# A change to a kernel

A Trainium2 kernel in Tile for eight cores. Each change is traced through the code before it is run; then its result is given, and at the end why.

## The inputs

From the reference program:

~~~python
kernel_name = 'mk_flamingo_gated_d1_seqx_r8_03339c'
~~~

The reference program's inputs, by name, type and shape, before any split over the cores:

~~~text
x: bfloat16 [4, 256, 128]
ctx_768: bfloat16 [4, 512, 96]
g_xattn: bfloat16 [1]
g_ffn: bfloat16 [1]
L0_xattn_Wq: bfloat16 [128, 128]
L0_xattn_bq: bfloat16 [128]
L0_xattn_Wk: bfloat16 [96, 128]
L0_xattn_bk: bfloat16 [128]
L0_xattn_Wv: bfloat16 [96, 128]
L0_xattn_bv: bfloat16 [128]
L0_ffn_norm1_w: bfloat16 [128]
L0_ffn_norm2_w: bfloat16 [128]
L0_ffn_wq: bfloat16 [128, 128]
L0_ffn_wk: bfloat16 [128, 128]
L0_ffn_wv: bfloat16 [128, 128]
L0_ffn_wo: bfloat16 [128, 128]
L0_ffn_router_w: bfloat16 [128, 8]
L0_ffn_sh_gate: bfloat16 [128, 256]
L0_ffn_sh_up: bfloat16 [128, 256]
L0_ffn_sh_down: bfloat16 [256, 128]
L0_ffn_e_gate: bfloat16 [8, 128, 256]
L0_ffn_e_up: bfloat16 [8, 128, 256]
L0_ffn_e_down: bfloat16 [8, 256, 128]
~~~

## The kernel

This version passes the check below. Parts that the changes do not touch are left out, as marked.

~~~python
import concourse.bass as bass
from concourse import mybir
from concourse.masks import make_identity
BF = mybir.dt.bfloat16
F32 = mybir.dt.float32
ALU = mybir.AluOpType
ACTF = mybir.ActivationFunctionType
AX = mybir.AxisListType
ENG = mybir.EngineType
LNEXP = "natural_log_exp_and_others"
SILU = "silu_and_others"
Z_LO, Z_HI = 1e-24, 1e30
NEED = 18 * 1024
EPS_HI, EPS_LO = 0.01129150390625, 2.2172927856445312e-05
def input_shard_spec():
    pair = ("core_a", "core_b")
    return {"x": (pair, None, None), "ctx_768": (pair, None, None)}
def kernel(tc, ins, outs):
    nc = tc.nc
    out = outs[0]
    x, ctx = ins["x"], ins["ctx_768"]
    W = {k[3:]: v for k, v in ins.items() if k.startswith("L0_")}
    with tc.sbuf_pool(name="sb", bufs=1) as sb, tc.psum_pool(name="ps", bufs=7) as ps, tc.psum_pool(name="pd", bufs=1) as pd:
        def psum(shape, dt=F32):
            return ps.tile(shape, dt, name="pst", tag="ps")
        def T(shape, dt, name):
            return sb.tile(shape, dt, name=name)
        def load(name, shape, src, eng=nc.sync):
            t = T(shape, BF, name)
            eng.dma_start(out=t[:], in_=src)
            return t
        def col(name, w, eng=nc.gpsimd):
            return load(name, [128, 1], w.rearrange("(p o) -> p o", o=1), eng)
        def row(w):
            return w.rearrange("(o p) -> o p", o=1)
        with tc.manual_schedule(engines={ENG.Pool, ENG.SP, ENG.DVE, ENG.Activation}):
# ... lines 37 to 84 left out
            nc.vector.memset(cn[:], 0.0)
            onec = T([128, 1], BF, "onec")
            nc.vector.memset(onec[:], 1.0)
        half = nc.partition_id() % 2
        def wt(kind, e):
            if e == 0:
                return (shg[:], shu[:], shd[:])[kind]
            return (eg[:, e - 1, :], eu[:, e - 1, :], ed[:, e - 1])[kind]
        def ln_exp(name, src, bias, n, scale=1.0, TT=T):
            a = TT([128, n], F32, name + "_l")
            nc.scalar.activation(a[:], src, ACTF.Ln, bias=bias[:], scale=scale)
            r = TT([128, n], F32, name)
            e = nc.scalar.activation(r[:], a[:], ACTF.Exp, scale=-0.5)
            return r, e
        wqd = wqm[:].rearrange("p i r -> p (i r)")[:, 0:512].rearrange("p (i c) -> p i c", i=4)
        n1f = T([128, 1], F32, "n1f")
        n1q = T([128, 1], F32, "n1q")
        n2f = T([128, 1], F32, "n2f")
# ... lines 103 to 105 left out
        tgx = T([128, 1], F32, "tgx")
        tgf = T([128, 1], F32, "tgf")
        kT = T([128, 512], BF, "kT")
        qT = T([128, 256], BF, "qT")
        cT = T([96, 512], BF, "cT")
        def small_weights():
            nc.gpsimd.tensor_copy(n1f[:], n1[:])
            nc.gpsimd.tensor_scalar(n1q[:], n1[:], 8.0 ** -0.5, None, ALU.mult)
            nc.gpsimd.tensor_scalar(wks[:], wk[:], n1f[:], None, ALU.mult)
            for i in range(4):
                nc.gpsimd.tensor_scalar(wqd[:, i, :].rearrange("p (j r) -> p j r", r=32)[:, :, 8 * i:8 * i + 8],
                                        wq[:].rearrange("p (j r) -> p j r", r=32)[:, :, 8 * i:8 * i + 8], n1q[:], None, ALU.mult)
            nc.gpsimd.tensor_scalar(wvs[:], wv[:], n1f[:], None, ALU.mult)
        dm = pd.tile([128, 512], F32, name="dm")
        def warm(n, w=1):
            while n > 0:
                k = min(n, w)
                nc.tensor.matmul(dm[:, 0:128 * k], wz[:, 0:128], wz[:, 0:128 * k], start=True, stop=True)
                n -= k
        def tanh_exp(name, g):
            a = T([128, 1], F32, name + "_e")
            nc.scalar.activation(a[:], g[:], ACTF.Exp, scale=2.0)
            return a
        def tanh_col(name, a, dst):
            b = T([128, 1], F32, name + "_p")
            nc.vector.tensor_scalar(b[:], a[:], 1.0, None, ALU.add)
            c = T([128, 1], F32, name + "_r")
            nc.vector.reciprocal(c[:], b[:])
            nc.vector.tensor_scalar(dst[:], c[:], -2.0, 1.0, ALU.mult, ALU.add)
        def gather(res, cn):
            every = T([128, 8, 128], BF, "every")
            counts = T([128, 8, 2], BF, "counts")
            with tc.collective(replica_groups=[list(range(8))], shared_outs=[every[:], counts[:]], sems=1) as cc:
                (recv,) = cc.sems
                cc.remote_dma_broadcast_einops(counts[:], cn[:], remote_sem=recv, repeat="R p f -> S p R f")
                cc.remote_dma_broadcast_einops(every[:], res[:], remote_sem=recv, repeat="R p f -> S p R f")
                cc.wait_inc(recv, 32, acquire=[every[:], counts[:]])
            nc.sync.dma_start(out=out.rearrange("b (p t) d -> p b (t d)", t=2),
                              in_=every[:].rearrange("p (b t) f -> p b (t f)", t=2))
            return counts
        def fast():
            nc.tensor.matmul(dm[:, 0:128], wz[:, 0:128], wz[:, bass.ds(half * 128, 128)], start=True, stop=True)
            warm(12, 4)
            ctp = psum([96, 4, 128], BF)
            for c in range(4):
                nc.tensor.transpose(ctp[:, c, :], cs[:, c, :], ident[:])
            warm(2)
            st = T([128, 2, 6], F32, "st")
            mv = T([128, 2, 2], F32, "mv")
# ... lines 155 to 165 left out
            kp = [psum([128, 256]) for c in range(2)]
            def keys(c):
                nc.tensor.matmul(kp[c][:], Wk[:], cT[:, c * 256:(c + 1) * 256], start=True, stop=True)
            for c in range(2):
# ... lines 170 to 176 left out
            vp = psum([128, 4, 128])
            def values(c):
                nc.tensor.matmul(vp[:, c, :], cT[:, c * 128:(c + 1) * 128], Wv[:], start=True, stop=True)
            for t in range(2):
# ... lines 181 to 192 left out
            for c in range(2):
                nc.scalar.copy(kT[:, c * 256:(c + 1) * 256], kp[c][:])
            for c in range(4):
                values(c)
            nc.vector.tensor_scalar(qT[:, 0:128], qp[0][:], bq[:], 128.0 ** -0.5, ALU.add, ALU.mult)
            nc.vector.tensor_scalar(qT[:, 128:256], qp[1][:], bq[:], 128.0 ** -0.5, ALU.add, ALU.mult)
            nc.gpsimd.tensor_scalar(tgx[:], tg2[:], -2.0, 1.0, ALU.mult, ALU.add)
            nc.gpsimd.tensor_scalar(bvt[:], bvb[:], tgx[:], None, ALU.mult)
            small_weights()
            PT = T([128, 2, 4, 128], BF, "PT")
            ss = [psum([128, 4, 128]) for t in range(2)]
            for t in range(2):
                for c in range(4):
                    nc.tensor.matmul(ss[t][:, c, :], kT[:, c * 128:(c + 1) * 128], qT[:, t * 128:(t + 1) * 128], start=True, stop=True)
                nc.scalar.activation(PT[:, t], ss[t][:], ACTF.Exp)
            nc.vector.scalar_tensor_tensor(vx[:, :, 0:128], vp[:], tgx[:], bvt[:].rearrange("p (o d) -> p o d", o=1).to_broadcast([128, 4, 128]), ALU.mult, ALU.add)
            warm(4)
            os_ = [psum([128, 129]) for t in range(2)]
            for t in range(2):
                for c in range(4):
                    nc.tensor.matmul(os_[t][:], PT[:, t, c, :], vx[:, c, :], start=c == 0, stop=c == 3)
            warm(34, 2)
            tgfe = tanh_exp("tgf", gf)
            x2 = T([128, 2, 128], F32, "x2")
            zs = T([128, 18], F32, "zs")
            st2 = T([128, 2, 6], F32, "st2")
            mv2 = T([128, 2, 2], F32, "mv2")
            rs = [T([128, 1], F32, f"rs{t}") for t in range(2)]
            h = T([128, 2, 128], BF, "h")
            hT = T([128, 256], BF, "hT")
            r23 = [None, None]
            nc.vector.reciprocal(rs[0][:], os_[0][:, 128:129])
            nc.vector.scalar_tensor_tensor(x2[:, 0, :], os_[0][:, 0:128], rs[0][:], xs[:, 0, :], ALU.mult, ALU.add)
            nc.vector.reciprocal(rs[1][:], os_[1][:, 128:129])
            nc.vector.bn_stats(st2[:, 0, :], x2[:, 0, :])
            nc.vector.scalar_tensor_tensor(x2[:, 1, :], os_[1][:, 0:128], rs[1][:], xs[:, 1, :], ALU.mult, ALU.add)
            nc.vector.bn_aggr(mv2[:, 0, :], st2[:, 0, :])
            r23[0], _ = ln_exp("r23a", mv2[:, 0, 1:2], eps11, 1, scale=1.0 + 1e-6)
            nc.vector.bn_stats(st2[:, 1, :], x2[:, 1, :])
            nc.vector.tensor_copy(zs[:, 0:1], os_[0][:, 128:129])
            nc.vector.bn_aggr(mv2[:, 1, :], st2[:, 1, :])
            r23[1], _ = ln_exp("r23b", mv2[:, 1, 1:2], eps11, 1, scale=1.0 + 1e-6)
            htp = [psum([128, 128], BF) for t in range(2)]
            r2l = T([128, 2], F32, "r2_l")
            r2 = T([128, 2], F32, "r2")
            for t in range(2):
                nc.vector.tensor_scalar(h[:, t, :], x2[:, t, :], mv2[:, t, 0:1], r23[t][:], ALU.subtract, ALU.mult)
                nc.tensor.transpose(htp[t][:], h[:, t, :], ident[:])
                warm(5 if t == 0 else 3)
            nc.scalar.copy(hT[:, 0:128], htp[0][:])
            nc.scalar.activation(r2l[:], mv2[:, :, 1], ACTF.Ln, bias=eps5[:])
            nc.vector.tensor_copy(zs[:, 1:2], os_[1][:, 128:129])
            nc.vector.tensor_copy(hT[:, 128:256], htp[1][:])
            kps = [psum([128, 128]) for c in range(2)]
            vps = psum([128, 2, 128])
            qps = [psum([128, 2, 128]) for c in range(2)]
            kt = T([128, 256], BF, "kt")
            qt = T([128, 4, 128], BF, "qt")
            nc.tensor.matmul(kps[0][:], wks[:], hT[:, 0:128], start=True, stop=True)
            nc.tensor.matmul(vps[:, 0, :], hT[:, 0:128], wvs[:], start=True, stop=True)
            warm(1)
            nc.scalar.copy(kt[:, 0:128], kps[0][:])
            nc.scalar.activation(r2[:], r2l[:], ACTF.Exp, scale=-0.5)
            for i in range(4):
                nc.tensor.matmul(qps[i // 2][:, i % 2, :], wqd[:, i, :], hT[:, bass.ds(half * 128, 128)], start=True, stop=True)
            nc.tensor.matmul(kps[1][:], wks[:], hT[:, 128:256], start=True, stop=True)
            nc.tensor.matmul(vps[:, 1, :], hT[:, 128:256], wvs[:], start=True, stop=True)
            warm(5)
            nc.vector.tensor_copy(qt[:, 0:2, :], qps[0][:])
            nc.scalar.copy(qt[:, 2:4, :], qps[1][:])
            nc.vector.tensor_copy(kt[:, 128:256], kps[1][:])
            nc.vector.tensor_copy(vs[:, :, :, 0:8], vps[:].rearrange("p c (h d) -> p c h d", d=8))
            pt = T([128, 4, 2, 4, 128], BF, "pt")
            sc = {}
            def scores(j, c):
                s = psum([128, 4, 128])
                nc.tensor.matmul(s[:], kt[32 * j:32 * j + 32, c * 128:(c + 1) * 128], qt[32 * j:32 * j + 32], start=True, stop=True)
                sc[j, c] = s
            def exps(j, c):
                nc.scalar.activation(pt[:, j, c], sc[j, c][:], ACTF.Exp)
            cx = T([128, 16, 8], BF, "cx")
            cxT = [T([64, 128], BF, f"cxT{i}") for i in range(2)]
            def av(j):
                for i in range(4):
                    for c in range(2):
                        hd = 4 * j + i
                        nc.tensor.matmul(o[j // 2][:, hd % 8, :], pt[:, j, c, i, :], vs[:, c, hd, :], start=c == 0, stop=c == 1)
            def norm(hf, n=0):
                rz = T([128, 8, 1], F32, f"rz{hf}")
                nc.vector.reciprocal(rz[:], o[hf][:, :, 8:9])
                nc.vector.tensor_mul(cx[:, 8 * hf:8 * hf + 8, :], o[hf][:, :, 0:8], rz[:].to_broadcast([128, 8, 8]))
                cxp = psum([64, 128], BF)
                nc.tensor.transpose(cxp[:], cx[:, 8 * hf:8 * hf + 8, :].rearrange("p h d -> p (h d)"), ident[:])
                warm(n)
                nc.vector.tensor_copy(cxT[hf][:], cxp[:])
            x2o = T([128, 128], F32, "x2o")
            nc.gpsimd.tensor_copy(x2o[:], x2[:].rearrange("p t d -> p (t d)")[:, bass.ds(half * 128, 128)])
            mo = T([128, 2], F32, "mo")
            nc.gpsimd.tensor_copy(mo[:], mv2[:].rearrange("p t d -> p (t d)")[:, bass.ds(half * 2, 2)])
            ro = T([128, 1], F32, "ro")
            nc.gpsimd.tensor_copy(ro[:], r2[:, bass.ds(half, 1)])
            Xo = T([128, 128], F32, "Xo")
            nc.gpsimd.tensor_scalar(Xo[:], x2o[:], mo[:, 0:1], ro[:], ALU.subtract, ALU.mult)
            Xh = T([128, 128], BF, "Xh")
            nc.gpsimd.tensor_copy(Xh[:], Xo[:])
            Xl = T([128, 128], BF, "Xl")
            nc.gpsimd.tensor_tensor(Xl[:], Xo[:], Xh[:], ALU.subtract)
            tanh_col("tgf", tgfe, tgf)
            nc.vector.tensor_copy(n2f[:], n2[:])
            for i in (0, 2):
                s0 = psum([128, 2, 128])
                nc.tensor.matmul(s0[:], kt[0:32, 0:128], qt[0:32, i:i + 2, :], start=True, stop=True)
                nc.scalar.activation(pt[:, 0, 0, i:i + 2, :], s0[:], ACTF.Exp)
            scores(1, 0)
            scores(0, 1)
# ... lines 308 to 329 left out
            for k in range(2):
                nc.tensor.matmul(wop[:, 128:129], ones[:], epsr[:, k:k + 1], start=k == 0, stop=k == 1)
            nc.tensor.matmul(wop[:, 0:128], ident[:], Xh[:], start=True, stop=False)
            nc.tensor.matmul(wop[:, 0:128], ident[:], Xl[:], start=False, stop=False)
            warm(1)
            av(3)
            nc.tensor.matmul(wop[:, 0:128], cxT[0][:], wo[0:64, :], start=False, stop=False)
            warm(8)
            nc.vector.tensor_copy(zs[:, 2:10], o[0][:, :, 8])
            norm(1, 6)
            nc.vector.tensor_copy(zs[:, 10:18], o[1][:, :, 8])
            nc.tensor.matmul(wop[:, 0:128], cxT[1][:], wo2[:], start=False, stop=True)
            warm(15)
            X2 = wop[:, 0:128]
            sq = T([128, 129], F32, "sq")
            msq = T([128, 1], F32, "msq")
            nc.scalar.activation(sq[:], wop[:], ACTF.Square, accum_out=msq[:])
            r4l = T([128, 1], F32, "r4_l")
            r4 = T([128, 1], F32, "r4")
            nc.scalar.activation(r4l[:], msq[:], ACTF.Ln, scale=1.0 / 128)
            nc.scalar.activation(r4[:], r4l[:], ACTF.Exp, scale=-0.5)
            nc.scalar.preload_act_table_set(SILU)
            zl = T([128, 18], F32, "zl")
            nc.vector.tensor_scalar(zl[:], zs[:], Z_HI, None, ALU.is_le)
            zo = T([128, 18], F32, "zo")
            zc = T([128, 1], F32, "zc")
            nc.vector.scalar_tensor_tensor(zo[:], zs[:], Z_LO, zl[:], ALU.is_ge, ALU.mult, accum_out=zc[:])
            acc0 = T([128, 128], F32, "acc0")
            nc.vector.scalar_tensor_tensor(acc0[:], X2, tgf[:], x2o[:], ALU.mult, ALU.add)
            h2 = T([128, 128], BF, "h2")
            nc.vector.tensor_scalar(h2[:], X2, r4[:], None, ALU.mult)
            h2p = psum([128, 128], BF)
            nc.tensor.transpose(h2p[:], h2[:], ident[:])
            warm(6)
            h2T = T([128, 128], BF, "h2T")
            nc.vector.tensor_scalar(h2T[:], h2p[:], n2f[:], None, ALU.mult)
            nc.vector.tensor_copy(cn[:, 0:1], zc[:])
            lp = psum([128, 8])
            nc.tensor.matmul(lp[:], h2T[:], rw[:], start=True, stop=True)
            fin = psum([128, 128])
            def ffn_in(es, kind):
                n = len(es)
                g = psum([128, n, 2, 128])
                for k, e in enumerate(es):
                    for c in range(2):
                        nc.tensor.matmul(g[:, k, c, :], wt(kind, e)[:, c * 128:(c + 1) * 128], h2T[:], start=True, stop=True)
                return g
            def silu(es, g):
                sg = T([128, len(es), 2, 128], BF, f"sg{es[0]}")
                nc.scalar.activation(sg[:], g[:], ACTF.Silu)
                return sg
            def mul(es, sg, u):
                hd = T([128, len(es), 2, 128], BF, f"hd{es[0]}")
                nc.vector.tensor_mul(hd[:], u[:], sg[:])
                return hd
            def down(es, hd):
                yp = psum([128, len(es), 128])
                for k, e in enumerate(es):
                    for c in range(2):
                        nc.tensor.matmul(yp[:, k, :], hd[:, k, c, :], wt(2, e)[:, c, :], start=c == 0, stop=c == 1)
                return yp
            def scale(es, yp):
                ty = T([128, len(es), 128], BF, f"ty{es[0]}")
                for k, e in enumerate(es):
                    nc.scalar.activation(ty[:, k, :], yp[:, k, :], ACTF.Copy, scale=comb[:, e - 1:e])
                return ty
            def add(es, ty, first=False, last=False):
                for k in range(len(es)):
                    nc.tensor.matmul(fin[:], ident[:], ty[:, k, :], start=first and k == 0, stop=last and k == len(es) - 1)
            A, B, C, D, S = (1, 2), (3, 4), (5, 6), (7, 8), (0,)
            gS = ffn_in(S, 0)
            gA = ffn_in(A, 0)
            uA = ffn_in(A, 1)
            uS = ffn_in(S, 1)
            gB = ffn_in(B, 0)
            top = T([128, 8], F32, "top")
            nc.vector.max(top[:], lp[:])
            hm = T([128, 1], F32, "hm")
            nc.vector.tensor_scalar(hm[:], top[:, 0:1], -0.5, None, ALU.mult)
            sS = silu(S, gS)
            th = T([128, 8], F32, "th")
            nc.scalar.activation(th[:], top[:], ACTF.Tanh, bias=hm[:], scale=0.5)
            sA = silu(A, gA)
            uSs = T([128, 1, 2, 128], BF, "uSs")
            nc.scalar.copy(uSs[:], uS[:])
            sB = silu(B, gB)
            m1 = T([128, 8], F32, "m1")
            nc.vector.tensor_scalar(m1[:], lp[:], top[:, 0:1], None, ALU.is_ge)
            mk = T([128, 8], F32, "mk")
            nc.vector.tensor_scalar(mk[:], lp[:], top[:, 1:2], 0.5, ALU.is_ge, ALU.mult)
            sgn = T([128, 8], F32, "sgn")
            nc.gpsimd.tensor_sub(sgn[:], m1[:], mk[:])
            hS = T([128, 1, 2, 128], BF, "hd0")
            nc.gpsimd.tensor_mul(hS[:], uSs[:], sS[:])
            den = T([128, 8], F32, "den")
            nc.vector.tensor_scalar(den[:], th[:], -1.0, 1.0, ALU.mult, ALU.add)
            rden = T([128, 8], F32, "rden")
            nc.vector.reciprocal(rden[:], den[:])
            ex = T([128, 8], F32, "ex")
            Z = T([128, 1], F32, "Z")
            nc.vector.scalar_tensor_tensor(ex[:], th[:], 1.0, rden[:], ALU.add, ALU.mult, accum_out=Z[:])
            gC = ffn_in(C, 0)
            sC = silu(C, gC)
            uB = ffn_in(B, 1)
            gD = ffn_in(D, 0)
            hA = mul(A, sA, uA)
            dh = T([128, 1], F32, "dh")
            nc.vector.tensor_scalar(dh[:], ex[:, 1:2], -0.5, 0.5, ALU.mult, ALU.add)
            rZ = T([128, 1], F32, "rZ")
            nc.vector.reciprocal(rZ[:], Z[:])
            tw = T([128, 1], F32, "tw")
            nc.scalar.activation(tw[:], dh[:], ACTF.Tanh, scale=rZ[:])
            sD = silu(D, gD)
            yA = down(A, hA)
            uC = ffn_in(C, 1)
            hB = mul(B, sB, uB)
            comb = T([128, 8], F32, "comb")
            nc.vector.scalar_tensor_tensor(comb[:], sgn[:], tw[:], mk[:], ALU.mult, ALU.add)
            cg = T([128, 2], F32, "cg")
            nc.gpsimd.tensor_scalar(cg[:], comb[:, 6:8], tgf[:], None, ALU.mult)
            for c in range(2):
                nc.tensor.matmul(fin[:], hS[:, 0, c, :], shd[:, c, :], start=c == 0, stop=False)
            uD = ffn_in(D, 1)
            hC = mul(C, sC, uC)
            tA = scale(A, yA)
            yB = down(B, hB)
            tB = scale(B, yB)
            hD = T([128, 2, 2, 128], BF, "hd7")
            nc.vector.tensor_mul(hD[:, 0], uD[:, 0], sD[:, 0])
            add(A, tA)
            yC = down(C, hC)
            nc.vector.tensor_mul(hD[:, 1], uD[:, 1], sD[:, 1])
            y7 = psum([128, 128])
            for c in range(2):
                nc.tensor.matmul(y7[:], hD[:, 0, c, :], wt(2, 7)[:, c, :], start=c == 0, stop=c == 1)
            add(B, tB)
            tC = scale(C, yC)
            y8 = psum([128, 128])
            for c in range(2):
                nc.tensor.matmul(y8[:], hD[:, 1, c, :], wt(2, 8)[:, c, :], start=c == 0, stop=c == 1)
            add(C, tC, last=True)
            f7 = T([128, 128], F32, "f7")
            nc.vector.scalar_tensor_tensor(f7[:], y7[:], cg[:, 0:1], acc0[:], ALU.mult, ALU.add)
            f8 = T([128, 128], F32, "f8")
            nc.vector.scalar_tensor_tensor(f8[:], y8[:], cg[:, 1:2], f7[:], ALU.mult, ALU.add)
            nc.vector.scalar_tensor_tensor(res[:], fin[:], tgf[:], f8[:], ALU.mult, ALU.add)
        def slow():
            def T(shape, dt, name):
                return sb.tile(shape, dt, name="g_" + name)
            PT = T([128, 4, 256], BF, "PT")
            for t in range(2):
# ... lines 481 to 484 left out
                P = T([128, 512], BF, f"P{t}")
# ... lines 486 to 506 left out
            for t in range(2):
                nc.vector.tensor_scalar(h[:, t, :], x2[:, t, :], mv2[:, t, 0:1], r23[:, t:t + 1], ALU.subtract, ALU.mult)
                htp = psum([128, 128], BF)
                nc.tensor.transpose(htp[:], h[:, t, :], ident[:])
                nc.vector.tensor_copy(hT[:, t * 128:(t + 1) * 128], htp[:])
            kps = psum([128, 256])
            nc.tensor.matmul(kps[:], wks[:], hT[:], start=True, stop=True)
            qps = psum([128, 4, 128])
            for i in range(4):
                nc.tensor.matmul(qps[:, i, :], wqd[:, i, :], hT[:, bass.ds(half * 128, 128)], start=True, stop=True)
            vps = psum([128, 2, 128])
            for c in range(2):
                nc.tensor.matmul(vps[:, c, :], hT[:, c * 128:(c + 1) * 128], wvs[:], start=True, stop=True)
            kt = T([128, 256], BF, "kt")
            nc.scalar.copy(kt[:], kps[:])
            qt = T([128, 512], BF, "qt")
            nc.vector.tensor_copy(qt[:], qps[:].rearrange("p i q -> p (i q)"))
            nc.vector.tensor_copy(vs[:, :, :, 0:8], vps[:].rearrange("p c (h d) -> p c h d", d=8))
            x2o = T([128, 128], F32, "x2o")
            nc.gpsimd.tensor_copy(x2o[:], x2[:].rearrange("p t d -> p (t d)")[:, bass.ds(half * 128, 128)])
            mo = T([128, 2], F32, "mo")
            nc.gpsimd.tensor_copy(mo[:], mv2[:].rearrange("p t d -> p (t d)")[:, bass.ds(half * 2, 2)])
            ro = T([128, 1], F32, "ro")
            nc.gpsimd.tensor_copy(ro[:], r2[:, bass.ds(half, 1)])
            Xo = T([128, 128], F32, "Xo")
            nc.gpsimd.tensor_scalar(Xo[:], x2o[:], mo[:, 0:1], ro[:], ALU.subtract, ALU.mult)
            cx = T([128, 16, 8], BF, "cx")
            cxT = [T([64, 128], BF, f"cxT{i}") for i in range(2)]
            for hf in range(2):
                o = psum([128, 8, 9])
                for hd in range(8 * hf, 8 * hf + 8):
                    j, i = hd // 4, hd % 4
                    s = psum([128, 256])
                    nc.tensor.matmul(s[:], qt[32 * j:32 * j + 32, i * 128:(i + 1) * 128], kt[32 * j:32 * j + 32, :], start=True, stop=True)
                    nm = sb.tile([128, 1], F32, name="g_nmh", bufs=2)
                    nc.vector.tensor_reduce(nm[:], s[:], AX.X, ALU.max, negate=True)
                    P = sb.tile([128, 256], BF, name="g_Ph", bufs=2)
# ... lines 544 to 547 left out
                    pt = sb.tile([128, 2, 128], BF, name="g_pt", bufs=2)
# ... lines 549 to 587 left out
            Z = T([128, 1], F32, "Z")
# ... lines 589 to 600 left out
            acc = sb.tile([128, 128], F32, name="g_acc", bufs=2)
            nc.vector.tensor_copy(acc[:], X2[:])
            for e in range(9):
# ... lines 604 to 608 left out
                sg = sb.tile([128, 2, 128], BF, name="g_sg", bufs=2)
                nc.scalar.activation(sg[:], gp[:], ACTF.Silu)
                hd = sb.tile([128, 2, 128], BF, name="g_hd", bufs=2)
# ... lines 612 to 615 left out
                nxt = sb.tile([128, 128], F32, name="g_acc", bufs=2)
# ... lines 617 to 634 left out
~~~

## The check

Each version is built for the chip and then run in the instruction-level simulator with its race detector on. The run must end, and the outputs must be finite and agree with the reference within bounds. A version can fail by a data race, a semaphore race, a deadlock, NaN or inf, wrong values, a read of memory that it has not written, or a refusal by the build. The simulator fills memory that was never written with NaN and refuses most reads of bytes that still belong to an earlier tile. Tile gives a tile its slot at its first write; tiles of one tag take their slots in the order in which the code first writes them, while other ready work may be reordered; a deadlock over slots is found when the kernel is built. The race detector takes semaphore waits and drains, with what follows from them, as order. Queue order serves between TensorE's matmuls and transposes, except in the row-tile case below; on another engine it does not order a compute instruction's write after an earlier compute instruction's read, whatever the distance. It also counts as data races, when nothing orders them, two engines on one PSUM bank and 32-partition quadrant, reads included; two matmuls from different row tiles of one tiling mode into one bank and quadrant; and two Pool instructions in which different Q7 cores both read or both write the same 16 partitions, the cores being counted from each operand's start partition. A wait on an engine's compute instruction covers its earlier compute instructions. Most reads of SBUF or PSUM bytes last written under another tensor's name are refused, padding included.

## Change 1, to the kernel above

~~~diff
--- before.py
+++ after.py
@@ -85,7 +85,7 @@
             nc.vector.memset(cn[:], 0.0)
             onec = T([128, 1], BF, "onec")
             nc.vector.memset(onec[:], 1.0)
-        half = nc.partition_id() % 2
+        ix = {}
         def wt(kind, e):
             if e == 0:
                 return (shg[:], shu[:], shd[:])[kind]
@@ -108,6 +108,12 @@
         kT = T([128, 512], BF, "kT")
         qT = T([128, 256], BF, "qT")
         cT = T([96, 512], BF, "cT")
+        rwf = T([128, 8], F32, "rwf")
+        rwh = T([128, 8], BF, "rwh")
+        rwl = T([128, 8], BF, "rwl")
+        woT = T([128, 128], BF, "woT")
+        wrh = T([64, 2, 8], BF, "wrh")
+        wrl = T([64, 2, 8], BF, "wrl")
         def small_weights():
             nc.gpsimd.tensor_copy(n1f[:], n1[:])
             nc.gpsimd.tensor_scalar(n1q[:], n1[:], 8.0 ** -0.5, None, ALU.mult)
@@ -116,6 +122,7 @@
                 nc.gpsimd.tensor_scalar(wqd[:, i, :].rearrange("p (j r) -> p j r", r=32)[:, :, 8 * i:8 * i + 8],
                                         wq[:].rearrange("p (j r) -> p j r", r=32)[:, :, 8 * i:8 * i + 8], n1q[:], None, ALU.mult)
             nc.gpsimd.tensor_scalar(wvs[:], wv[:], n1f[:], None, ALU.mult)
+            nc.gpsimd.tensor_copy(n2f[:], n2[:])
         dm = pd.tile([128, 512], F32, name="dm")
         def warm(n, w=1):
             while n > 0:
@@ -144,7 +151,8 @@
                               in_=every[:].rearrange("p (b t) f -> p b (t f)", t=2))
             return counts
         def fast():
-            nc.tensor.matmul(dm[:, 0:128], wz[:, 0:128], wz[:, bass.ds(half * 128, 128)], start=True, stop=True)
+            ix["pe"] = nc.tensor.partition_id() % 2
+            nc.tensor.matmul(dm[:, 0:128], wz[:, 0:128], wz[:, bass.ds(ix["pe"] * 128, 128)], start=True, stop=True)
             warm(12, 4)
             ctp = psum([96, 4, 128], BF)
             for c in range(4):
@@ -199,6 +207,7 @@
             nc.gpsimd.tensor_scalar(tgx[:], tg2[:], -2.0, 1.0, ALU.mult, ALU.add)
             nc.gpsimd.tensor_scalar(bvt[:], bvb[:], tgx[:], None, ALU.mult)
             small_weights()
+            ix["pool"] = nc.gpsimd.partition_id() % 2
             PT = T([128, 2, 4, 128], BF, "PT")
             ss = [psum([128, 4, 128]) for t in range(2)]
             for t in range(2):
@@ -211,8 +220,12 @@
             for t in range(2):
                 for c in range(4):
                     nc.tensor.matmul(os_[t][:], PT[:, t, c, :], vx[:, c, :], start=c == 0, stop=c == 3)
-            warm(34, 2)
+            warm(24, 2)
+            wtp = psum([128, 128], BF)
+            nc.tensor.transpose(wtp[:], wo[:], ident[:])
+            warm(10, 2)
             tgfe = tanh_exp("tgf", gf)
+            nc.scalar.copy(woT[:], wtp[:])
             x2 = T([128, 2, 128], F32, "x2")
             zs = T([128, 18], F32, "zs")
             st2 = T([128, 2, 6], F32, "st2")
@@ -220,23 +233,27 @@
             rs = [T([128, 1], F32, f"rs{t}") for t in range(2)]
             h = T([128, 2, 128], BF, "h")
             hT = T([128, 256], BF, "hT")
-            r23 = [None, None]
+            r23l = T([128, 2], F32, "r23l")
+            r23 = T([128, 2], F32, "r23")
+            def rms1(t):
+                nc.scalar.activation(r23l[:, t:t + 1], mv2[:, t, 1:2], ACTF.Ln, bias=eps11[:], scale=1.0 + 1e-6)
+                nc.scalar.activation(r23[:, t:t + 1], r23l[:, t:t + 1], ACTF.Exp, scale=-0.5)
             nc.vector.reciprocal(rs[0][:], os_[0][:, 128:129])
             nc.vector.scalar_tensor_tensor(x2[:, 0, :], os_[0][:, 0:128], rs[0][:], xs[:, 0, :], ALU.mult, ALU.add)
             nc.vector.reciprocal(rs[1][:], os_[1][:, 128:129])
             nc.vector.bn_stats(st2[:, 0, :], x2[:, 0, :])
             nc.vector.scalar_tensor_tensor(x2[:, 1, :], os_[1][:, 0:128], rs[1][:], xs[:, 1, :], ALU.mult, ALU.add)
             nc.vector.bn_aggr(mv2[:, 0, :], st2[:, 0, :])
-            r23[0], _ = ln_exp("r23a", mv2[:, 0, 1:2], eps11, 1, scale=1.0 + 1e-6)
+            rms1(0)
             nc.vector.bn_stats(st2[:, 1, :], x2[:, 1, :])
             nc.vector.tensor_copy(zs[:, 0:1], os_[0][:, 128:129])
             nc.vector.bn_aggr(mv2[:, 1, :], st2[:, 1, :])
-            r23[1], _ = ln_exp("r23b", mv2[:, 1, 1:2], eps11, 1, scale=1.0 + 1e-6)
+            rms1(1)
             htp = [psum([128, 128], BF) for t in range(2)]
             r2l = T([128, 2], F32, "r2_l")
             r2 = T([128, 2], F32, "r2")
             for t in range(2):
-                nc.vector.tensor_scalar(h[:, t, :], x2[:, t, :], mv2[:, t, 0:1], r23[t][:], ALU.subtract, ALU.mult)
+                nc.vector.tensor_scalar(h[:, t, :], x2[:, t, :], mv2[:, t, 0:1], r23[:, t:t + 1], ALU.subtract, ALU.mult)
                 nc.tensor.transpose(htp[t][:], h[:, t, :], ident[:])
                 warm(5 if t == 0 else 3)
             nc.scalar.copy(hT[:, 0:128], htp[0][:])
@@ -254,13 +271,19 @@
             nc.scalar.copy(kt[:, 0:128], kps[0][:])
             nc.scalar.activation(r2[:], r2l[:], ACTF.Exp, scale=-0.5)
             for i in range(4):
-                nc.tensor.matmul(qps[i // 2][:, i % 2, :], wqd[:, i, :], hT[:, bass.ds(half * 128, 128)], start=True, stop=True)
+                nc.tensor.matmul(qps[i // 2][:, i % 2, :], wqd[:, i, :], hT[:, bass.ds(ix["pe"] * 128, 128)], start=True, stop=True)
             nc.tensor.matmul(kps[1][:], wks[:], hT[:, 128:256], start=True, stop=True)
             nc.tensor.matmul(vps[:, 1, :], hT[:, 128:256], wvs[:], start=True, stop=True)
             warm(5)
             nc.vector.tensor_copy(qt[:, 0:2, :], qps[0][:])
             nc.scalar.copy(qt[:, 2:4, :], qps[1][:])
             nc.vector.tensor_copy(kt[:, 128:256], kps[1][:])
+            aux = psum([128, 3, 8])
+            for k, r in enumerate((rwh, rwl)):
+                nc.tensor.matmul(aux[:, 2, :], hT[:, bass.ds(ix["pe"] * 128, 128)], r[:], start=k == 0, stop=k == 1)
+            for c in range(2):
+                for k, r in enumerate((rwh, rwl)):
+                    nc.tensor.matmul(aux[0:64, c, :], woT[:, 64 * c:64 * c + 64], r[:], start=k == 0, stop=k == 1)
             nc.vector.tensor_copy(vs[:, :, :, 0:8], vps[:].rearrange("p c (h d) -> p c h d", d=8))
             pt = T([128, 4, 2, 4, 128], BF, "pt")
             sc = {}
@@ -286,19 +309,31 @@
                 warm(n)
                 nc.vector.tensor_copy(cxT[hf][:], cxp[:])
             x2o = T([128, 128], F32, "x2o")
-            nc.gpsimd.tensor_copy(x2o[:], x2[:].rearrange("p t d -> p (t d)")[:, bass.ds(half * 128, 128)])
+            nc.gpsimd.tensor_copy(x2o[:], x2[:].rearrange("p t d -> p (t d)")[:, bass.ds(ix["pool"] * 128, 128)])
             mo = T([128, 2], F32, "mo")
-            nc.gpsimd.tensor_copy(mo[:], mv2[:].rearrange("p t d -> p (t d)")[:, bass.ds(half * 2, 2)])
+            nc.gpsimd.tensor_copy(mo[:], mv2[:].rearrange("p t d -> p (t d)")[:, bass.ds(ix["pool"] * 2, 2)])
+            nc.gpsimd.tensor_scalar(rwf[:], rw[:], n2f[:], None, ALU.mult)
+            nc.gpsimd.tensor_copy(rwh[:], rwf[:])
+            nc.gpsimd.tensor_sub(rwl[:], rwf[:], rwh[:])
             ro = T([128, 1], F32, "ro")
-            nc.gpsimd.tensor_copy(ro[:], r2[:, bass.ds(half, 1)])
+            nc.gpsimd.tensor_copy(ro[:], r2[:, bass.ds(ix["pool"], 1)])
             Xo = T([128, 128], F32, "Xo")
             nc.gpsimd.tensor_scalar(Xo[:], x2o[:], mo[:, 0:1], ro[:], ALU.subtract, ALU.mult)
             Xh = T([128, 128], BF, "Xh")
             nc.gpsimd.tensor_copy(Xh[:], Xo[:])
             Xl = T([128, 128], BF, "Xl")
             nc.gpsimd.tensor_tensor(Xl[:], Xo[:], Xh[:], ALU.subtract)
+            nc.vector.tensor_copy(wrh[:], aux[0:64, 0:2, :])
+            nc.vector.tensor_sub(wrl[:], aux[0:64, 0:2, :], wrh[:])
+            lx = T([128, 8], F32, "lx")
+            nc.vector.tensor_copy(lx[:], aux[:, 2, :])
             tanh_col("tgf", tgfe, tgf)
-            nc.vector.tensor_copy(n2f[:], n2[:])
+            ri = T([128, 2], F32, "ri")
+            nc.vector.reciprocal(ri[:], r23[:])
+            rio = T([128, 1], F32, "rio")
+            nc.gpsimd.tensor_copy(rio[:], ri[:, bass.ds(ix["pool"], 1)])
+            lxs = T([128, 8], F32, "lxs")
+            nc.gpsimd.tensor_scalar(lxs[:], lx[:], ro[:], rio[:], ALU.mult, ALU.mult)
             for i in (0, 2):
                 s0 = psum([128, 2, 128])
                 nc.tensor.matmul(s0[:], kt[0:32, 0:128], qt[0:32, i:i + 2, :], start=True, stop=True)
@@ -334,11 +369,16 @@
             warm(1)
             av(3)
             nc.tensor.matmul(wop[:, 0:128], cxT[0][:], wo[0:64, :], start=False, stop=False)
+            lp = psum([128, 8])
+            nc.tensor.matmul(lp[:], cxT[0][:], wrh[:, 0, :], start=True, stop=False)
+            nc.tensor.matmul(lp[:], cxT[0][:], wrl[:, 0, :], start=False, stop=False)
             warm(8)
             nc.vector.tensor_copy(zs[:, 2:10], o[0][:, :, 8])
             norm(1, 6)
             nc.vector.tensor_copy(zs[:, 10:18], o[1][:, :, 8])
             nc.tensor.matmul(wop[:, 0:128], cxT[1][:], wo2[:], start=False, stop=True)
+            nc.tensor.matmul(lp[:], cxT[1][:], wrh[:, 1, :], start=False, stop=False)
+            nc.tensor.matmul(lp[:], cxT[1][:], wrl[:, 1, :], start=False, stop=True)
             warm(15)
             X2 = wop[:, 0:128]
             sq = T([128, 129], F32, "sq")
@@ -348,130 +388,116 @@
             r4 = T([128, 1], F32, "r4")
             nc.scalar.activation(r4l[:], msq[:], ACTF.Ln, scale=1.0 / 128)
             nc.scalar.activation(r4[:], r4l[:], ACTF.Exp, scale=-0.5)
-            nc.scalar.preload_act_table_set(SILU)
             zl = T([128, 18], F32, "zl")
             nc.vector.tensor_scalar(zl[:], zs[:], Z_HI, None, ALU.is_le)
             zo = T([128, 18], F32, "zo")
             zc = T([128, 1], F32, "zc")
             nc.vector.scalar_tensor_tensor(zo[:], zs[:], Z_LO, zl[:], ALU.is_ge, ALU.mult, accum_out=zc[:])
-            acc0 = T([128, 128], F32, "acc0")
-            nc.vector.scalar_tensor_tensor(acc0[:], X2, tgf[:], x2o[:], ALU.mult, ALU.add)
+            lt = T([128, 8], F32, "lt")
+            nc.vector.tensor_add(lt[:], lp[:], lxs[:])
+            top = T([128, 8], F32, "top")
+            nc.vector.max(top[:], lt[:])
+            dl = T([128, 8], F32, "dl")
+            nc.vector.tensor_scalar(dl[:], top[:], top[:, 0:1], None, ALU.subtract)
+            ex = T([128, 8], F32, "ex")
+            Z = T([128, 1], F32, "Z")
+            nc.scalar.activation(ex[:], dl[:], ACTF.Exp, scale=r4[:], accum_out=Z[:])
+            nc.scalar.preload_act_table_set(SILU)
+            m1 = T([128, 8], F32, "m1")
+            nc.vector.tensor_scalar(m1[:], lt[:], top[:, 0:1], None, ALU.is_ge)
+            mk = T([128, 8], F32, "mk")
+            nc.vector.tensor_scalar(mk[:], lt[:], top[:, 1:2], 0.5, ALU.is_ge, ALU.mult)
+            sgn = T([128, 8], F32, "sgn")
+            nc.gpsimd.tensor_sub(sgn[:], m1[:], mk[:])
             h2 = T([128, 128], BF, "h2")
             nc.vector.tensor_scalar(h2[:], X2, r4[:], None, ALU.mult)
             h2p = psum([128, 128], BF)
             nc.tensor.transpose(h2p[:], h2[:], ident[:])
             warm(6)
+            dh = T([128, 1], F32, "dh")
+            nc.vector.tensor_scalar(dh[:], ex[:, 1:2], -0.5, 0.5, ALU.mult, ALU.add)
+            rZ = T([128, 1], F32, "rZ")
+            nc.vector.reciprocal(rZ[:], Z[:])
             h2T = T([128, 128], BF, "h2T")
             nc.vector.tensor_scalar(h2T[:], h2p[:], n2f[:], None, ALU.mult)
             nc.vector.tensor_copy(cn[:, 0:1], zc[:])
-            lp = psum([128, 8])
-            nc.tensor.matmul(lp[:], h2T[:], rw[:], start=True, stop=True)
-            fin = psum([128, 128])
-            def ffn_in(es, kind):
-                n = len(es)
-                g = psum([128, n, 2, 128])
+            acc0 = T([128, 128], F32, "acc0")
+            nc.vector.scalar_tensor_tensor(acc0[:], X2, tgf[:], x2o[:], ALU.mult, ALU.add)
+            def ffn_in(es, kind, g=None):
+                g = psum([128, len(es), 2, 128]) if g is None else g
                 for k, e in enumerate(es):
                     for c in range(2):
                         nc.tensor.matmul(g[:, k, c, :], wt(kind, e)[:, c * 128:(c + 1) * 128], h2T[:], start=True, stop=True)
                 return g
-            def silu(es, g):
-                sg = T([128, len(es), 2, 128], BF, f"sg{es[0]}")
-                nc.scalar.activation(sg[:], g[:], ACTF.Silu)
-                return sg
-            def mul(es, sg, u):
-                hd = T([128, len(es), 2, 128], BF, f"hd{es[0]}")
-                nc.vector.tensor_mul(hd[:], u[:], sg[:])
-                return hd
-            def down(es, hd):
-                yp = psum([128, len(es), 128])
+            sg = T([128, 9, 2, 128], BF, "sg")
+            hd = T([128, 9, 2, 128], BF, "hd")
+            def silu(e, n, g):
+                nc.scalar.activation(sg[:, e:e + n], g, ACTF.Silu)
+            def mul(e, n, u):
+                nc.vector.tensor_mul(hd[:, e:e + n], u, sg[:, e:e + n])
+            def down(es, yp=None, first=True, last=True):
+                yp = psum([128, len(es), 128]) if yp is None else yp
                 for k, e in enumerate(es):
                     for c in range(2):
-                        nc.tensor.matmul(yp[:, k, :], hd[:, k, c, :], wt(2, e)[:, c, :], start=c == 0, stop=c == 1)
+                        nc.tensor.matmul(yp[:, k, :], hd[:, e, c, :], wt(2, e)[:, c, :], start=first and c == 0, stop=last and c == 1)
                 return yp
-            def scale(es, yp):
-                ty = T([128, len(es), 128], BF, f"ty{es[0]}")
-                for k, e in enumerate(es):
-                    nc.scalar.activation(ty[:, k, :], yp[:, k, :], ACTF.Copy, scale=comb[:, e - 1:e])
-                return ty
-            def add(es, ty, first=False, last=False):
-                for k in range(len(es)):
-                    nc.tensor.matmul(fin[:], ident[:], ty[:, k, :], start=first and k == 0, stop=last and k == len(es) - 1)
-            A, B, C, D, S = (1, 2), (3, 4), (5, 6), (7, 8), (0,)
-            gS = ffn_in(S, 0)
+            ty = T([128, 8, 128], BF, "ty")
+            def scale(e, y):
+                nc.scalar.activation(ty[:, e, :], y, ACTF.Copy, scale=comb[:, e - 1:e])
+            def add(e, last=False):
+                nc.tensor.matmul(fin[:], ident[:], ty[:, e, :], start=False, stop=last)
+            A, B, C, D = (1, 2), (3, 4), (5, 6), (7, 8)
             gA = ffn_in(A, 0)
             uA = ffn_in(A, 1)
-            uS = ffn_in(S, 1)
             gB = ffn_in(B, 0)
-            top = T([128, 8], F32, "top")
-            nc.vector.max(top[:], lp[:])
-            hm = T([128, 1], F32, "hm")
-            nc.vector.tensor_scalar(hm[:], top[:, 0:1], -0.5, None, ALU.mult)
-            sS = silu(S, gS)
-            th = T([128, 8], F32, "th")
-            nc.scalar.activation(th[:], top[:], ACTF.Tanh, bias=hm[:], scale=0.5)
-            sA = silu(A, gA)
-            uSs = T([128, 1, 2, 128], BF, "uSs")
-            nc.scalar.copy(uSs[:], uS[:])
-            sB = silu(B, gB)
-            m1 = T([128, 8], F32, "m1")
-            nc.vector.tensor_scalar(m1[:], lp[:], top[:, 0:1], None, ALU.is_ge)
-            mk = T([128, 8], F32, "mk")
-            nc.vector.tensor_scalar(mk[:], lp[:], top[:, 1:2], 0.5, ALU.is_ge, ALU.mult)
-            sgn = T([128, 8], F32, "sgn")
-            nc.gpsimd.tensor_sub(sgn[:], m1[:], mk[:])
-            hS = T([128, 1, 2, 128], BF, "hd0")
-            nc.gpsimd.tensor_mul(hS[:], uSs[:], sS[:])
-            den = T([128, 8], F32, "den")
-            nc.vector.tensor_scalar(den[:], th[:], -1.0, 1.0, ALU.mult, ALU.add)
-            rden = T([128, 8], F32, "rden")
-            nc.vector.reciprocal(rden[:], den[:])
-            ex = T([128, 8], F32, "ex")
-            Z = T([128, 1], F32, "Z")
-            nc.vector.scalar_tensor_tensor(ex[:], th[:], 1.0, rden[:], ALU.add, ALU.mult, accum_out=Z[:])
+            uB = ffn_in(B, 1)
             gC = ffn_in(C, 0)
-            sC = silu(C, gC)
-            uB = ffn_in(B, 1)
+            S = psum([128, 2, 2, 128])
+            ffn_in((0,), 0, S[:, 0:1])
+            ffn_in((0,), 1, S[:, 1:2])
+            uC = ffn_in(C, 1)
             gD = ffn_in(D, 0)
-            hA = mul(A, sA, uA)
-            dh = T([128, 1], F32, "dh")
-            nc.vector.tensor_scalar(dh[:], ex[:, 1:2], -0.5, 0.5, ALU.mult, ALU.add)
-            rZ = T([128, 1], F32, "rZ")
-            nc.vector.reciprocal(rZ[:], Z[:])
+            uD = ffn_in(D, 1)
+            silu(1, 1, gA[:, 0:1])
+            silu(2, 1, gA[:, 1:2])
+            silu(3, 2, gB[:])
             tw = T([128, 1], F32, "tw")
             nc.scalar.activation(tw[:], dh[:], ACTF.Tanh, scale=rZ[:])
-            sD = silu(D, gD)
-            yA = down(A, hA)
-            uC = ffn_in(C, 1)
-            hB = mul(B, sB, uB)
+            silu(5, 2, gC[:])
+            silu(0, 1, S[:, 0:1])
+            silu(7, 2, gD[:])
+            mul(1, 1, uA[:, 0:1])
+            mul(2, 1, uA[:, 1:2])
+            mul(3, 2, uB[:])
             comb = T([128, 8], F32, "comb")
             nc.vector.scalar_tensor_tensor(comb[:], sgn[:], tw[:], mk[:], ALU.mult, ALU.add)
-            cg = T([128, 2], F32, "cg")
-            nc.gpsimd.tensor_scalar(cg[:], comb[:, 6:8], tgf[:], None, ALU.mult)
-            for c in range(2):
-                nc.tensor.matmul(fin[:], hS[:, 0, c, :], shd[:, c, :], start=c == 0, stop=False)
-            uD = ffn_in(D, 1)
-            hC = mul(C, sC, uC)
-            tA = scale(A, yA)
-            yB = down(B, hB)
-            tB = scale(B, yB)
-            hD = T([128, 2, 2, 128], BF, "hd7")
-            nc.vector.tensor_mul(hD[:, 0], uD[:, 0], sD[:, 0])
-            add(A, tA)
-            yC = down(C, hC)
-            nc.vector.tensor_mul(hD[:, 1], uD[:, 1], sD[:, 1])
-            y7 = psum([128, 128])
-            for c in range(2):
-                nc.tensor.matmul(y7[:], hD[:, 0, c, :], wt(2, 7)[:, c, :], start=c == 0, stop=c == 1)
-            add(B, tB)
-            tC = scale(C, yC)
-            y8 = psum([128, 128])
-            for c in range(2):
-                nc.tensor.matmul(y8[:], hD[:, 1, c, :], wt(2, 8)[:, c, :], start=c == 0, stop=c == 1)
-            add(C, tC, last=True)
-            f7 = T([128, 128], F32, "f7")
-            nc.vector.scalar_tensor_tensor(f7[:], y7[:], cg[:, 0:1], acc0[:], ALU.mult, ALU.add)
+            cg = T([128, 1], F32, "cg")
+            nc.gpsimd.tensor_scalar(cg[:], comb[:, 7:8], tgf[:], None, ALU.mult)
+            mul(5, 2, uC[:])
+            mul(0, 1, S[:, 1:2])
+            mul(7, 1, uD[:, 0:1])
+            mul(8, 1, uD[:, 1:2])
+            yA = down(A)
+            yB = down(B)
+            yC = down(C)
+            scale(1, yA[:, 0, :])
+            scale(2, yA[:, 1, :])
+            scale(3, yB[:, 0, :])
+            scale(4, yB[:, 1, :])
+            scale(5, yC[:, 0, :])
+            fin = psum([128, 128])
+            down((0,), fin[:].rearrange("p (o d) -> p o d", o=1), last=False)
+            add(1)
+            add(2)
+            y7 = down((7,))
+            y8 = down((8,))
+            nc.vector.tensor_scalar(ty[:, 6, :], yC[:, 1, :], comb[:, 5:6], None, ALU.mult)
+            nc.vector.tensor_scalar(ty[:, 7, :], y7[:, 0, :], comb[:, 6:7], None, ALU.mult)
+            for e in range(3, 7):
+                add(e)
+            add(7, last=True)
             f8 = T([128, 128], F32, "f8")
-            nc.vector.scalar_tensor_tensor(f8[:], y8[:], cg[:, 1:2], f7[:], ALU.mult, ALU.add)
+            nc.vector.scalar_tensor_tensor(f8[:], y8[:, 0, :], cg[:], acc0[:], ALU.mult, ALU.add)
             nc.vector.scalar_tensor_tensor(res[:], fin[:], tgf[:], f8[:], ALU.mult, ALU.add)
         def slow():
             def T(shape, dt, name):
@@ -513,7 +539,7 @@
             nc.tensor.matmul(kps[:], wks[:], hT[:], start=True, stop=True)
             qps = psum([128, 4, 128])
             for i in range(4):
-                nc.tensor.matmul(qps[:, i, :], wqd[:, i, :], hT[:, bass.ds(half * 128, 128)], start=True, stop=True)
+                nc.tensor.matmul(qps[:, i, :], wqd[:, i, :], hT[:, bass.ds(ix["pe"] * 128, 128)], start=True, stop=True)
             vps = psum([128, 2, 128])
             for c in range(2):
                 nc.tensor.matmul(vps[:, c, :], hT[:, c * 128:(c + 1) * 128], wvs[:], start=True, stop=True)
@@ -523,11 +549,11 @@
             nc.vector.tensor_copy(qt[:], qps[:].rearrange("p i q -> p (i q)"))
             nc.vector.tensor_copy(vs[:, :, :, 0:8], vps[:].rearrange("p c (h d) -> p c h d", d=8))
             x2o = T([128, 128], F32, "x2o")
-            nc.gpsimd.tensor_copy(x2o[:], x2[:].rearrange("p t d -> p (t d)")[:, bass.ds(half * 128, 128)])
+            nc.gpsimd.tensor_copy(x2o[:], x2[:].rearrange("p t d -> p (t d)")[:, bass.ds(ix["pool"] * 128, 128)])
             mo = T([128, 2], F32, "mo")
-            nc.gpsimd.tensor_copy(mo[:], mv2[:].rearrange("p t d -> p (t d)")[:, bass.ds(half * 2, 2)])
+            nc.gpsimd.tensor_copy(mo[:], mv2[:].rearrange("p t d -> p (t d)")[:, bass.ds(ix["pool"] * 2, 2)])
             ro = T([128, 1], F32, "ro")
-            nc.gpsimd.tensor_copy(ro[:], r2[:, bass.ds(half, 1)])
+            nc.gpsimd.tensor_copy(ro[:], r2[:, bass.ds(ix["pool"], 1)])
             Xo = T([128, 128], F32, "Xo")
             nc.gpsimd.tensor_scalar(Xo[:], x2o[:], mo[:, 0:1], ro[:], ALU.subtract, ALU.mult)
             cx = T([128, 16, 8], BF, "cx")
~~~

### Trace

1. Hunks, in order.
 - `half` gives way to `ix = {}`; per-engine indices are stored later.
 - New SBUF tiles `rwf`, `rwh`, `rwl`, `woT`, `wrh`, `wrl`; each is its own name in `sb`, bufs=1.
 - `small_weights` gains `nc.gpsimd.tensor_copy(n2f[:], n2[:])`.
 - `ix["pe"]` is set at the head of `fast`, `ix["pool"]` after `small_weights()`.
 - `warm(34, 2)` splits into 24 and 10 around a transpose of `wo` into `wtp` (tag ps); `woT` is copied from it.
 - `r23l`, `r23` become [128, 2] tiles with `rms1`.
 - New PSUM tile `aux` [128, 3, 8] with six matmuls that read `hT`, `woT`, `rwh`, `rwl`.
 - Pool block: index swap, and writers of `rwf`, `rwh`, `rwl`; then `wrh`, `wrl`, `lx`, `ri`, `rio`, `lxs`.
 - `lp` moves up to four accumulating matmuls; top-2 logic moves to `lt`; `ex` comes from an Exp.
 - The FFN is rewritten with `sg`, `hd`, `ty`, shared bank `S`, and a late `fin`.
 - `slow` swaps `half` for `ix`.

2. `ix`. `ix["pe"]` is assigned on the first line of `fast`, ahead of `hT[:, bass.ds(ix["pe"] * 128, 128)]`. `ix["pool"]` is assigned after `small_weights()`, ahead of `x2[...][:, bass.ds(ix["pool"] * 128, 128)]`. Values are 0 or 1, so the slices are 0:128 or 128:256 of 256 columns, in range. For `slow`, the call site is in left-out lines; nothing is claimed about it.

3. `n2f`. It was written by DVE late; now Pool writes it in `small_weights`, called before the first printed readers, `rwf` and `h2T`. The writer precedes both in code order.

4. `wtp` and `woT`. The transpose of `wo` [128, 128] bf16 lands in a bf16 PSUM tile, then `nc.scalar.copy(woT[:], wtp[:])` reads PSUM on ScalarE, which is legal. The copy comes before the `aux` matmuls, so `woT` has its writer. The slice `woT[:, 64 * c:64 * c + 64]` covers columns 0:64 and 64:128, giving 64 output partitions, matching `aux[0:64, c, :]`.

5. `r23`. `rms1(0)` and `rms1(1)` each write one column of `r23l` and `r23`. The `h` loop reads `r23[:, t:t + 1]` after both calls. `nc.vector.reciprocal(ri[:], r23[:])` reads both columns later. All bytes are written before reads.

6. `aux`: who writes the operands `rwh` and `rwl` before the matmuls? The first new matmul is `nc.tensor.matmul(aux[:, 2, :], hT[:, bass.ds(ix["pe"] * 128, 128)], r[:], start=k == 0, stop=k == 1)`. First trip k=0: r = `rwh`, a [128, 8] bf16 tile. Second trip k=1: r = `rwl`. The next loop does c=0 and c=1 with both again, so six reads in all.
 - The tiles are created beside `cT` by `T(...)`, which writes nothing.
 - `small_weights` writes `n1f`, `n1q`, `wks`, `wqd`, `wvs`, `n2f`; neither `rwh` nor `rwl` is in it.
 - The only printed writers are `nc.gpsimd.tensor_copy(rwh[:], rwf[:])` and `nc.gpsimd.tensor_sub(rwl[:], rwf[:], rwh[:])`. They stand after the `mo` copy, below `vs`, `pt`, `scores`, `av` and `norm`.
 - Those lines are straight code in the body of `fast`, not in a function called earlier.
 - The names are new in this diff, and the left-out lines are untouched, so no unseen line writes them.

7. Could reordering rescue it? Dependencies are drawn from the order in which the code accesses tiles. In that order the matmul reads `rwh` with no earlier write, so no read-after-write edge exists; the later Pool write is ordered after the read instead. The slot of `rwh` is given at its first write, which comes after the read. On every schedule the matmul meets bytes never written under that name. If that read were let through, the NaN fill would enter `aux`, then `wrh`, `wrl`, `lx` and `lp`. This is a certain failure.

8. `aux` accumulation itself. `aux[:, 2, :]` starts and stops before `aux[0:64, 0, :]` starts, and that before column group 1. The Trainium skill's PSUM page states that `first_mm` clears bits and not data in the bank, so closed groups keep their values. 24 fp32 columns fit one bank; `nc.vector.tensor_sub(wrl[:], aux[0:64, 0:2, :], wrh[:])` has just one PSUM input. These are sound.

9. `lp`. Matmuls run start on `wrh[:, 0, :]`, end on `wrl[:, 1, :]`, with K=64 from `cxT`, and `lp` has its own tile, so the open `wop` group is not cleared. `nc.vector.tensor_add(lt[:], lp[:], lxs[:])` has one PSUM and one SBUF input.

10. PSUM slots in the FFN, 7 in tag ps. First writes run `gA`, `uA`, `gB`, `uB`, `gC`, `S`, `uC` (seven), after `wop`, `lp` and `h2p`. `h2p` is freed by `h2T`, `lp` by `mk`, `wop` by `acc0`; none of those needs a later FFN tile. `gD` then takes a slot freed by `silu(2, ...)` and `uD` one freed by `mul(2, ...)` or `silu(3, ...)`; their inputs are already produced. `yA`, `yB`, `yC`, `fin`, `y7`, `y8` are six. No cycle appears.

11. `fin`. `down((0,), ..., last=False)` opens with start at c=0, then `add(1)` to `add(7, last=True)` accumulate; `ty` columns 1 to 7 are written by `scale` for 1 to 5 and by DVE for 6 and 7 before their adds. Expert 8 goes through `y8` and `cg` into `f8`. Complete.

12. Weighing. The FFN rewrite, the bank shares and the slots close. The `aux` matmuls read `rwh` and `rwl` ahead of their only writers, with certainty, and this is met before any NaN could reach an output. The expected failure is a read of memory not written; a build refusal of the same read is the nearest alternative.

Verdict before the run: it reads memory that it has not written, or goes out of bounds (chance of passing: 3 in 100).

### Result

The version read memory that it had not written, or went out of bounds.

~~~text
concourse.bass_interp.WorkerFailure: Worker process crashed during simulation: 1 (exit code 1), 2 (exit code 1), 3 (exit code 1), 4 (exit code 1), 5 (exit code 1), 6 (exit code 1), 7 (exit code 1), 8 (exit code 1)
Worker 1 raised RuntimeError: Attempt to read data for sbuf tensor rwh_194 (id: 54) accessed memory that's uninitialized
(The other workers' errors are in this exception's `raised`, and on stderr.)
~~~

## Trying a fix

Steps 6 and 7 found this: `rwh_194` in the message is the tile `rwh`, read uninitialized by the first `aux` matmul. A repair must put the writers of `rwf`, `rwh` and `rwl` ahead of the `aux` matmuls in code order; the end of `small_weights`, just behind `n2f`, serves all three.

~~~diff
--- before.py
+++ after.py
@@ -124,4 +124,7 @@
             nc.gpsimd.tensor_scalar(wvs[:], wv[:], n1f[:], None, ALU.mult)
             nc.gpsimd.tensor_copy(n2f[:], n2[:])
+            nc.gpsimd.tensor_scalar(rwf[:], rw[:], n2f[:], None, ALU.mult)
+            nc.gpsimd.tensor_copy(rwh[:], rwf[:])
+            nc.gpsimd.tensor_sub(rwl[:], rwf[:], rwh[:])
         dm = pd.tile([128, 512], F32, name="dm")
         def warm(n, w=1):
@@ -313,7 +316,4 @@
             mo = T([128, 2], F32, "mo")
             nc.gpsimd.tensor_copy(mo[:], mv2[:].rearrange("p t d -> p (t d)")[:, bass.ds(ix["pool"] * 2, 2)])
-            nc.gpsimd.tensor_scalar(rwf[:], rw[:], n2f[:], None, ALU.mult)
-            nc.gpsimd.tensor_copy(rwh[:], rwf[:])
-            nc.gpsimd.tensor_sub(rwl[:], rwf[:], rwh[:])
             ro = T([128, 1], F32, "ro")
             nc.gpsimd.tensor_copy(ro[:], r2[:, bass.ds(ix["pool"], 1)])
~~~

With the writers inside `small_weights`, every `aux` matmul has an earlier write of `rwh` and `rwl` to wait for. The move adds no tile and no PSUM slot, and all three operations start at partition 0. It rests on `rw` being loaded by then, which is likely since its load is in left-out lines. What remains is what the first fault hid: the new router logits might differ from the reference near a tie. They look sound on the page. Chance of passing: 84 in 100.

The patched version passed the check.

The pass confirms that the moved writers cure the fault and that nothing behind it fails in the simulator; the patched version was not run on a chip. The guess that `rw` is loaded by then, in left-out lines, held. No part of the change is given up; the three Pool operations now only stand ahead of the `x2o` and `mo` copies. Just before `aux = psum([128, 3, 8])` was another place, untested.

## Why change 1 failed

The deciding rule is that most reads, a matmul's operands among them, need an earlier write of those bytes under the same tile's name, and Tile takes earlier from the code order; the need for a write comes from the stated check, and the order from how Tile draws its dependencies. Before the change the router matmul read `rw[:]` itself, so no prepared copy could be late.

A chip would be harmed too (not run): the matmuls would take whatever bytes lie there instead of the scaled router weights, and the routing would follow from them.

The trace in hindsight. The forecast before the run was right, with the right cause. Step 6 decided it, by listing the reads and finding no writer above them; step 7 added that reordering cannot help.

Step 10 is false in "`lp` by `mk`": `mk` reads `lt`, and the last reader of `lp` is `nc.vector.tensor_add(lt[:], lp[:], lxs[:])`. Its seven tiles before `gD` and six after `uD` recount correctly, as do the 24 columns of step 8.

The pass of the patched version, which keeps `aux`, `lp` and the FFN rewrite, bears out the conclusions of steps 8 to 11 in the simulator. Step 2 left the call site of `slow` open, in left-out lines.

To carry over. When a change adds tiles that one engine prepares and another consumes, find for each new name the first read in code order and check that its writer stands above it, since Tile makes no read wait for a write that the code places later.
